# A change to a kernel

A Trainium2 kernel in raw Bass. Each change is traced through the code before it is run; then its result is given, and at the end why.

## The inputs

The reference program's inputs, by name, type and shape:

~~~text
x: float32 [4, 256, 48, 48]
L0_conv_w1: float32 [128, 256, 7, 7]
L0_conv_b1: float32 [128]
L0_conv_w2: float32 [49, 128, 1, 1]
L0_conv_b2: float32 [49]
L0_conv_bn_gamma: float32 [49]
L0_conv_bn_beta: float32 [49]
L0_conv_bn_mean: float32 [49]
L0_conv_bn_var: float32 [49]
L0_ffn_Wr: float32 [256, 8]
L0_ffn_br: float32 [8]
L0_ffn_W1: float32 [8, 256, 512]
L0_ffn_b1: float32 [8, 512]
L0_ffn_W2: float32 [8, 512, 256]
L0_ffn_b2: float32 [8, 256]
L0_ffn_gamma: float32 [256]
L0_ffn_beta: float32 [256]
~~~

## The kernel

This version passes the check below. Parts that the changes do not touch are left out, as marked.

~~~python
from contextlib import ExitStack
import concourse.bass as bass
from concourse import mybir
from concourse.bass import ds
ALU = mybir.AluOpType
ACT = mybir.ActivationFunctionType
F32 = mybir.dt.float32
F32R = mybir.dt.float32r
F16 = mybir.dt.float16
U32 = mybir.dt.uint32
AX = mybir.AxisListType
P = 128
B, C, HH, WW = 4, 256, 48, 48
KS = 7
ROWS = [3, 0, 1, 2, 4, 5, 6]
TAPS = KS * KS
SIDE = HH // 2
IMGS = B * 4
PIX = SIDE * SIDE
N = IMGS * PIX
SB = N // B
CC = C // P
CMID = 128
TR = 4
TT = TR * SIDE
NT = SIDE // TR
BI = IMGS // B
MO = 6
TILES = SIDE // MO
POINTS = [p for a in (1.0, 0.625, 1.5, 0.375, 3.0) for p in (a, -a)] + [0.0]
NP = len(POINTS) + 1
PAIRS = (NP - 2) // 2
ROWT = SIDE * TILES
BW = BI * ROWT
VCOLS = NP * TR * TILES
V_TURNS = CC * NT // 2
OG = 16
# ... lines 38 to 40 left out
EPAD = 66
# ... lines 42 to 48 left out
class Steps:
    def __init__(self, eng, sem, run, per, first=0):
        self.eng, self.sem, self.base, self.n = eng, sem, run * per, first
    def did(self, ins):
        self.n += 1
        ins.then_inc(self.sem, 1)
    def settle(self):
        after(self.eng, self.sem, self.base + self.n)
    def at(self, n):
# ... lines 58 to 77 left out
    data, taps, back = np.zeros((NP, NP)), np.zeros((NP, KS)), np.zeros(NP)
# ... lines 79 to 96 left out
    data = toom_tables()[0]
# ... lines 98 to 105 left out
def tap_table():
# ... lines 107 to 111 left out
    return t.reshape(OG * KS, NP * OG)
BROWS = 5
TB = BROWS * SIDE
NB = -(-SIDE // BROWS)
TL = PIX - (NB - 1) * TB
BLK = 3
R = KS // 2
EDGE = [w for w in range(SIDE) if w < R or w >= SIDE - R]
HHS = [(d, h) for d in (-1, 0, 1) for h in range(BROWS) if h - R < BROWS * (d + 1) and h + R >= BROWS * d]
XB = 3
SBANKS, OBANKS = 3, 3
EARLY = IMGS - BI
GROUPS = ((0, EARLY, 8), (EARLY, BI, SIDE))
EARLY_SLOTS = {(7, 0): 4, (7, 1): 4, (8, 0): 4, (8, 1): 4, (9, 0): 3, (9, 1): 3, (10, 0): 3, (10, 1): 3, (11, 0): 3, (11, 1): 2}
LATE_SLOTS = {8: 2, 9: 3, 10: 3, 11: 3}
TURN_AT = {2: 0, 4: 1, 5: 2, 6: 3}
STATS_AT = {8: 0, 11: 1, 14: 2}
SHIFTS = 64
T_SUMS = (NB + 1) // 2
T_STEPS = T_SUMS + 2 * NB + 2
# ... lines 132 to 147 stand in the diff
    OGS = CMID // OG
    PAIRS_OG = OGS // 2
    U_TURNS = PAIRS_OG * PIECES // 2
# ... lines 151 to 153 left out
    XBUFS = 3
    POOL_SET = 3
    BACK = [float(v) for v in toom_tables()[2]]
    with ExitStack() as ctx:
        def sb(name, shape, dt):
            return ctx.enter_context(nc.sbuf_tensor(name, shape, dt))
        def ps(name, shape):
            return ctx.enter_context(nc.psum_tensor(name, shape, F32))
        def sem(name):
            return ctx.enter_context(nc.semaphore(name))
        U = sb("U", [P, NP, 2, PIECES, CMID], F16)
# ... lines 165 to 171 stand in the diff
        Gt = sb("Gt", [OG * KS, NP * OG], F32)
        st = sb("st", [TT, 2, NT, 6], F32)
        mv = sb("mv", [TT, 2, NT, 2], F32)
        ve = sb("ve", [TT, 2, NT], F32)
        nmean = sb("nmean1", [TT, 2, NT], F32)
        shift = sb("shift1", [TT, 2, NT], F32)
        rstd = sb("rstd", [TT, 2, NT], F32)
# ... lines 179 to 185 stand in the diff
        ones = sb("ones", [P, P], F32)
        b1s = sb("b1s", [CMID, 1], F32)
        mags = sb("mags", [OG * KS, OGS], F32)
        sg = sb("sg", [P, PAIRS_OG, 4], F32)
        dg = sb("dg", [OG * KS, 2, OG * KS], F32)
        back_w = sb("back_w", [CMID, 1], F32)
# ... lines 192 to 198 stand in the diff
        UP = 2 * PIECES * CMID
        def spread_part(flat, at, d, imgs):
# ... lines 201 to 217 stand in the diff
        X = [Uf[0:TB, (X_FREE + s) * UP:(X_FREE + s) * UP + 2 * NB * C].rearrange("p (a t c) -> p a t c", a=2, t=NB) for s in range(XB)]
        small = [Uf[:, (X_FREE + s) * UP + 2 * NB * C:(X_FREE + s + 1) * UP].bitcast(F32) for s in range(2)]
        rs = small[0][0:TB, 0:2 * NB * IMGS].rearrange("p (b t w i) -> p b t w i", b=B, t=NB, w=2)
        at = 2 * NB * IMGS
        st2 = small[0][0:TB, at:at + 6 * NB].rearrange("p (t x) -> p t x", t=NB)
        mv2 = small[0][0:TB, at + 6 * NB:at + 8 * NB].rearrange("p (t x) -> p t x", t=NB)
        ve2, nmean2, mhalf2 = (small[0][0:TB, at + k * NB:at + (k + 1) * NB] for k in (8, 9, 10))
        shifts = small[0][:, at + 11 * NB:at + 11 * NB + B]
        sT = small[1][0:NB * 2 * BI, 0:2 * TB].rearrange("p (s x) -> p s x", s=2)
        pM = ps("pM", [P, 3, 512])
        pV = ps("pV", [P, 2, 512])
        pL = ps("pL", [P, 512])
        pA = ps("pA", [P, 2, 512])
        pC = pA[:, 1, :]
        spread_banks = [pV[:, 0, :], pV[:, 1, :], pL]
        par_loaded = sem("par_loaded")
# ... lines 234 to 242 left out
        u_turned = sem("u_turned")
# ... lines 244 to 247 left out
        w2_turned = sem("w2_turned")
# ... lines 249 to 257 left out
        m_ready = sem("m_ready")
# ... lines 259 to 264 left out
        aT_ready = sem("aT_ready")
        ahi_ready = sem("ahi_ready")
        alo_ready = sem("alo_ready")
# ... lines 268 to 274 stand in the diff
        set_up2 = sem("set_up2")
        pads_set = sem("pads_set")
        spread = sem("spread")
# ... lines 278 to 291 left out
        ITEMS = [(g, d, h, k) for g, (_, _, slot) in enumerate(GROUPS) for d, h in HHS for k in range(SIDE // slot)]
        NU, NE = len(ITEMS), sum(EARLY_SLOTS.values())
        def blocks_of(d, h):
            if d:
                return (1, NB - 1) if d < 0 else (0, NB - 1)
            return 0, NB if (NB - 1) * BROWS + h < SIDE else NB - 1
# ... lines 298 to 301 left out
        def items_of(slots, key, first):
            if key not in slots:
                return range(0)
            at = first + sum(v for k, v in slots.items() if k < key)
            return range(at, at + slots[key])
        def spread_to(hl, u):
            g, d, h, k = ITEMS[u]
            slot = GROUPS[g][2]
            at = h * SIDE + k * slot
# ... lines 311 to 317 left out
        def halves(dram, n, tile):
            at = n * PIX
# ... lines 320 to 329 left out
        def u_in(u):
            banks = pA if u % 2 else pM[:, 0:2]
            return banks[:, :, 0:BW].rearrange("p z (k n) -> p z k n", n=2 * OG)
# ... lines 333 to 335 left out
        def v_out(hl, m):
            n, c, g = v_place(m)
            return V[:, (n // BI) % 2, hl, :, c, n % BI, g * 2 * TR * TILES:(g + 1) * 2 * TR * TILES]
        def v_in(m):
            return pV[:, m % 2, 0:BW].rearrange("p (k x) -> p k x", k=NP)
# ... lines 341 to 346 left out
        def l_bank(b, i):
            return pV[:, 0, :] if b == B - 1 and i % 2 == 0 else pL
        def a_bank(b, i, h):
# ... lines 350 to 355 stand in the diff
        @block.sync
        def _(sp):
            def load_x(n):
# ... lines 359 to 362 left out
                src = xt[n * PIX:(n + 1) * PIX, :].rearrange("(t p) c -> p t c", p=TT)
                sp.dma_start(xa[:, s], src).then_inc(x_loaded[s], 16)
            def store_xn(n):
                s = n % XBUFS
                sp.wait_ge(xn_ready, n + 1)
                dst = xn_d[n * PIX:(n + 1) * PIX, :].rearrange("(t p) c -> p t c", p=TT)
# ... lines 369 to 375 stand in the diff
            sp.dma_start(Gt[:, :], tap_d).then_inc(tap_loaded, 16)
            sp.dma_start(ident[:, :], ident_d).then_inc(id_loaded, 16)
            for g in range(2):
                load_w(sp, g)
# ... lines 380 to 386 stand in the diff
            for i in range(BI):
                store_xn(i)
# ... lines 389 to 401 stand in the diff
            def load_xn(n):
                if n >= 2:
                    sp.wait_ge(xlo_ready, n - 1)
                else:
                    sp.wait_ge(m_ready, NP * (B - 1) + XN_FREE)
                for src, dst in halves(xn_d, n, xn[:, n % 2]):
                    sp.dma_start(dst, src).then_inc(xn_loaded[n % 2], 16)
            def load_x(n):
                if n >= 2:
                    sp.wait_ge(t_step, (n - 2) * T_STEPS + T_SUMS)
                else:
# ... lines 413 to 428 stand in the diff
                for n in range(2):
                    load(n)
            for dst, src in const_loads:
                sp.dma_start(dst, src).then_inc(c_loaded, 16)
            for n in range(2, 4):
                load_xn(n)
            for n in range(IMGS):
                if n + 2 < IMGS:
# ... lines 437 to 448 stand in the diff
        @block.gpsimd
        def _(pool):
            nc.gpsimd.memset(mhalf[:, :], -0.5).then_inc(set_up, 1)
            nc.gpsimd.memset(ones[:, :], 1.0).then_inc(set_up, 1)
            nc.gpsimd.memset(E[:, :, NT * TAPS:], 0.0).then_inc(set_up, 1)
            pool.wait_ge(set_up, POOL_SET)
            def rsqrt(n):
# ... lines 456 to 460 left out
                nc.gpsimd.tensor_tensor(shift[:, n % 2], nmean[:, n % 2], rstd[:, n % 2],
                                        ALU.mult).then_inc(rstd_step, 1)
            rsqrt(0)
            rsqrt(1)
            rsqrt(2)
            pool.wait_ge(bn_step, 1)
# ... lines 467 to 472 stand in the diff
                nc.gpsimd.tensor_tensor(rstd, ve2, mhalf2, ALU.pow).then_inc(rstd_step2, 1)
                pool.wait_ge(rstd_step2, 2 * n + 1)
                nc.gpsimd.tensor_tensor(shift, nmean2, rstd, ALU.mult).then_inc(rstd_step2, 1)
            def clear(g, part):
                nc.gpsimd.memset(A[g][part][:, :, :, 0:(BROWS - R) * SIDE], 0.0).then_inc(a_zeroed, 1)
# ... lines 478 to 486 stand in the diff
            for hl in range(2):
                clear(1, (1, hl))
            pool.wait_ge(set_up2, 1)
            for n in range(IMGS):
                scale(n)
        @block.scalar
        def _(act):
            def normalise_x(n):
                act.wait_ge(rstd_step, 2 * (n + 1))
                for t in range(NT):
                    last = nc.scalar.activation(xa[:, n % XBUFS, t, :], xa[:, n % XBUFS, t, :], ACT.Identity,
                                                bias=shift[:, n % 2, t:t + 1], scale=rstd[:, n % 2, t:t + 1])
                last.then_inc(xn_ready, 1)
            def magnitude(g):
# ... lines 501 to 503 left out
                nc.scalar.activation(spots[0:OG * KS, 0:KS * C // OG, :], wst[g].rearrange("p (r n) -> p r n", n=OG), ACT.Abs,
                                     accum_out=mags[:, g:g + 1]).then_inc(mag_ready, 1)
            def v_high(m):
                b = m // (BI * V_TURNS)
                act.wait_ge(v_turned, m + 1)
                if b >= 2:
                    act.wait_ge(m_ready, NP * (b - 1))
                nc.scalar.copy(v_out(0, m), v_in(m)).then_inc(vhi_ready, 1)
            def u_high(u):
                act.wait_ge(u_turned, u + 1)
                nc.scalar.copy(u_out(0, u), u_in(u)).then_inc(uhi_ready, 1)
            def copy_m(b, p):
                act.wait_ge(m_ready, NP * b + 2 * p + 1)
# ... lines 517 to 520 left out
                nc.scalar.activation(msb[:, p % 2, :], pM[:, (NP * b + 2 * p) % 3, 0:BW], ACT.Copy,
                                     scale=BACK[2 * p]).then_inc(m_copied, 1)
            def relu(b, i):
                act.wait_ge(y_step, (b + 1) * Y_STEPS)
                k = ydata[:, i * PIX:(i + 1) * PIX]
                nc.scalar.activation(k, k, ACT.Relu, bias=b1s[:, 0:1], scale=back_w[:, 0:1]).then_inc(k1_ready, 1)
            def exp(b, i):
                act.wait_ge(sm_step, shifted(b, i))
# ... lines 529 to 540 stand in the diff
                    act.wait_ge(pads_set, n + 1)
                if n < XB:
                    act.wait_ge(m_ready, NP * (B - 1) + X_FREE + n + 1)
                if n >= XB:
                    act.wait_ge(o_ready, T_SUMS * (n - XB + 1))
                nc.scalar.copy(X[n % XB][:, 0], xn[:, n % 2]).then_inc(xhi_ready, 1)
# ... lines 547 to 550 left out
            def store_stats(b):
                act.wait_ge(stats_taken, b + 1)
                rows = stat_d[2 * b:2 * b + 2, :].rearrange("w (i x) -> (w i) x", i=BI)
                act.dma_start(rows[:, 0:(NB - 1) * TB].rearrange("q (t p) -> t q p", p=TB),
                              sT[0:(NB - 1) * 2 * BI, b % 2, :]).then_inc(stats_stored[b % 2], 16)
                act.dma_start(rows[:, (NB - 1) * TB:], sT[(NB - 1) * 2 * BI:, b % 2, 0:TL]).then_inc(stats_stored[b % 2], 16)
            def spread_high(items):
                for u in items:
                    act.wait_ge(spread, u + 1)
                    if u == 0:
                        act.wait_ge(m_ready, NP * (B - 1))
                        act.wait_ge(a_zeroed, 2)
                    if u == NE:
                        act.wait_ge(m_ready, NP * B)
                        act.wait_ge(a_zeroed, 4)
                    nc.scalar.copy(spread_to(0, u), spread_from(u)).then_inc(ahi_spread, 1)
# ... lines 567 to 572 left out
            for pair in range(PAIRS_OG):
# ... lines 574 to 581 left out
                if pair == 1:
                    act.wait_ge(w2_turned, 2)
                    nc.scalar.copy(w2T[:, :], pL[:, 0:TAPS]).then_inc(w2_ready, 1)
# ... lines 585 to 628 left out
        def _(dve):
            tt, stt = nc.vector.tensor_tensor, nc.vector.scalar_tensor_tensor
# ... lines 631 to 646 left out
            def v_low(m):
                dve.wait_ge(vhi_ready, m + 1)
                tt(v_out(1, m), v_in(m), v_out(0, m), ALU.subtract).then_inc(vlo_ready, 1)
            def u_low(u):
                dve.wait_ge(uhi_ready, u + 1)
                tt(u_out(1, u), u_in(u), u_out(0, u), ALU.subtract).then_inc(u_ready, 1)
            def tap_scale(pair):
                if pair == 0:
                    dve.wait_ge(id_loaded, 16)
                for a in range(2):
                    dve.wait_ge(mag_ready, 2 * pair + a + 1)
                    nc.vector.tensor_scalar(dg[:, a, :], ident[0:OG * KS, 0:OG * KS], mags[:, 2 * pair + a:2 * pair + a + 1], None,
                                            ALU.mult).then_inc(mags_spread, 1)
# ... lines 660 to 675 left out
                if pair >= 2:
                    dve.wait_ge(u_turned, U_PAIR * (pair - 1))
# ... lines 678 to 683 left out
            def y_points(b, p, between=()):
                s = Steps(dve, y_step, b, Y_STEPS, 0 if p == 0 else 8 * p - 6)
                dve.wait_ge(m_copied, PAIRS * b + p + 1)
                dve.wait_ge(m_ready, NP * b + 2 * p + 2)
# ... lines 688 to 702 left out
            def y_end(b, which):
# ... lines 704 to 706 left out
                dve.wait_ge(m_ready, NP * b + k + 1)
                m = tiles_of(pM[:, (NP * b + k) % 3, 0:BW])
                s.did(stt(y[o], m, BACK[k], y[o], ALU.mult, ALU.add))
            def shift_logits(b, i):
                s = Steps(dve, sm_step, b, SM_STEPS, shifted(b, i) - b * SM_STEPS - 3)
                L = l_bank(b, i)[0:TT, 0:NT * TAPS].rearrange("p (t k) -> p t k", t=NT)
# ... lines 713 to 718 left out
                s.did(stt(Et[:, i], L, 0.0, mx[:, i, :, None].broadcast_to([TT, NT, TAPS]),
                          ALU.max, ALU.subtract))
                s.at(shifted(b, i) - b * SM_STEPS)
            def normalise(b, i):
# ... lines 723 to 728 left out
                s.did(nc.vector.tensor_scalar(sm[:, i, :], sm[:, i, :], ATT_SCALE, None, ALU.mult))
                s.settle()
                s.did(tt(Et[:, i], Et[:, i], sm[:, i, :, None].broadcast_to([TT, NT, TAPS]), ALU.mult))
                s.at(normed(b, i) - b * SM_STEPS)
            def a_low(b, i):
# ... lines 734 to 742 stand in the diff
                                        ALU.subtract).then_inc(xlo_ready, 1)
            def sums(n):
                s = Steps(dve, t_step, n, T_STEPS)
# ... lines 746 to 749 left out
                for u in range(T_SUMS):
                    dve.wait_ge(o_ready, T_SUMS * n + u + 1)
                    rows, end = rows_of(2 * u), min(2 * u + 2, NB)
                    s.did(nc.vector.scalar_tensor_tensor(
                        ts_[0:rows, n % 2, 2 * u:end, :].rearrange("p t c -> p (t c)"),
                        pM[0:rows, (T_SUMS * n + u) % OBANKS, 0:(end - 2 * u) * C], 1.0 / ATT_SCALE,
                        xr[0:rows, n % 2, 2 * u:end, :].rearrange("p t c -> p (t c)"), ALU.mult, ALU.add))
                s.at(T_SUMS)
            def statistics(n):
                s = Steps(dve, t_step, n, T_STEPS, T_SUMS)
                s.settle()
                for t in range(NB):
# ... lines 762 to 772 left out
            def take_stats(b):
# ... lines 774 to 776 left out
                nc.vector.tensor_copy(sT[:, b % 2, :], pA[0:NB * 2 * BI, 0, 0:TB]).then_inc(stats_taken, 1)
            def spread_low(items):
                for u in items:
                    dve.wait_ge(ahi_spread, u + 1)
                    nc.vector.tensor_tensor(spread_to(1, u), spread_from(u), spread_to(0, u),
                                            ALU.subtract).then_inc(alo_spread, 1)
            def set_pads():
                dve.wait_ge(m_ready, NP * (B - 1) + XN_FREE)
                for s in range(2):
                    nc.vector.memset(xn[96:TB, s, NB - 1, :], 0.0).then_inc(pads_set, 1)
# ... lines 787 to 791 left out
            for pair in range(PAIRS_OG):
# ... lines 793 to 800 left out
                if pair == 0:
                    dve.wait_ge(par_loaded, 16 * 7)
                    s = Steps(dve, bn_step, 0, BN_STEPS)
                    s.did(nc.vector.tensor_scalar(bnp[:, 5:6], bnp[:, 4:5], 1e-5, None, ALU.add))
                    s.did(tt(bnp[:, 0:1], bnp[:, 0:1], bnp[:, 3:4], ALU.subtract))
# ... lines 806 to 812 stand in the diff
                for k in range(NP):
                    m = V_TURNS * BI * (b + 1) + 2 * k
                    if b < B - 1:
# ... lines 816 to 818 left out
                    first = early_items(k, 0) if b == B - 1 else ()
                    if b == B - 1 and 1 <= k <= BI:
                        shift_logits(b - 1, k - 1)
                    if k % 2 == 0 and k > 0:
                        y_points(b, k // 2 - 1, first)
# ... lines 824 to 829 left out
                    if LN_SLOT.get(k) is not None and BI * (b + 1) + LN_SLOT[k] < IMGS:
# ... lines 831 to 849 left out
            nc.vector.memset(mv2[96:TB, NB - 1, :], 0.0).then_inc(pads_set, 1)
# ... lines 851 to 868 left out
            dve.wait_ge(tokens_summed, IMGS)
# ... lines 870 to 878 left out
            nc.vector.tensor_scalar(mean[:, :], mean[:, :], 1.0 / SB, None, ALU.mult).then_inc(mean_step, 1)
            dve.wait_ge(mean_step, 4)
        @block.tensor
        def _(pe):
            def turn_v(m):
# ... lines 884 to 888 left out
                for r in range(2):
                    last = nc.tensor.matmul(v_in(m)[:, :, r * TR * TILES:(r + 1) * TR * TILES],
                                            xa[:, n % XBUFS, 2 * g + r, c * P:(c + 1) * P], Td[:, :],
                                            start=True, stop=True)
                last.then_inc(v_turned, 1)
            def turn_u(u):
# ... lines 895 to 899 left out
                for z in range(2):
                    piece = 2 * (u % U_PAIR) + z
                    c, row = piece // KS, ROWS[piece % KS]
                    for a in range(2):
                        last = nc.tensor.matmul(u_in(u)[:, z, :, a * OG:(a + 1) * OG],
                                                wst[2 * pair + a][:, row * C + c * P:row * C + (c + 1) * P],
                                                Gs[:, pair % 2, :], start=True, stop=True)
                last.then_inc(u_turned, 1)
# ... lines 908 to 911 left out
            def product(b, k, piece, hi_u, hi_v, start, stop):
                c, d = piece // KS, ROWS[piece % KS] - KS // 2
                first, end = TILES * max(0, -d), TILES * min(SIDE, SIDE - d)
# ... lines 915 to 918 left out
            def conv(b, k, c):
# ... lines 920 to 933 left out
                for piece in range(c * KS, (c + 1) * KS):
                    for hi_u, hi_v in ((0, 0), (0, 1), (1, 0)):
                        last = product(b, k, piece, hi_u, hi_v, piece == 0 and hi_u + hi_v == 0,
                                       piece == PIECES - 1 and hi_u == 1)
                if c == CC - 1:
                    last.then_inc(m_ready, 1)
            def logits(b, i):
# ... lines 941 to 947 left out
                L = l_bank(b, i)[0:TT, 0:NT * TAPS]
                nc.tensor.matmul(L, ones[0:1, 0:TT], brow[:, :, :].rearrange("p t k -> p (t k)"),
                                 start=True, stop=False)
                for t in range(NT):
                    at = i * PIX + t * TT
                    last = nc.tensor.matmul(L[:, t * TAPS:(t + 1) * TAPS], ydata[:, at:at + TT], w2T[:, :],
                                            start=False, stop=(t == NT - 1))
                last.then_inc(logits_ready, 1)
            def turn_a(b, i):
# ... lines 957 to 959 left out
                    pe.wait_ge(sm_step, shifted(b, BI - 1))
                elif b == B - 1 and i == 3:
# ... lines 962 to 971 stand in the diff
            pe.wait_ge(set_up, POOL_SET)
            for j in range(V_TURNS):
                turn_v(j)
            bound(0)
            for pair in range(PAIRS_OG):
                for j in range(U_PAIR):
                    turn_u(U_PAIR * pair + j)
                    if j < V_TURNS and pair + 1 < BI:
                        turn_v(V_TURNS * (pair + 1) + j)
                    if j == SCALE_AT and pair + 1 < PAIRS_OG:
# ... lines 982 to 1004 stand in the diff
                g = 0 if n < EARLY else 1
                for u in range(T_SUMS):
# ... lines 1007 to 1009 left out
                    for t in range(2 * u, min(2 * u + 2, NB)):
                        terms = [(d, a, x) for d in (0, -1, 1) if 0 <= t + d < NB
                                 for a, x in ((0, 0), (0, 1), (1, 0))]
                        for k, (d, a, x) in enumerate(terms):
                            ki, ko = rows_of(t + d), rows_of(t) if d >= 0 else R * SIDE
                            last = nc.tensor.matmul(
                                pM[0:ko, (T_SUMS * n + u) % OBANKS, (t % 2) * C:(t % 2 + 1) * C],
                                A[g][d, a][0:ki, n - GROUPS[g][0], t if d >= 0 else t - 1, 0:ko], X[n % XB][0:ki, x, t + d, :],
                                start=(k == 0), stop=(k == len(terms) - 1))
                    last.then_inc(o_ready, 1)
            def turn_stats(b):
# ... lines 1021 to 1023 left out
                nc.tensor.transpose(pA[0:NB * 2 * BI, 0, 0:TB], rs[:, b].rearrange("p t w i -> p (t w i)"),
                                    ident[0:TB, 0:TB]).then_inc(stats_turned, 1)
            def sum_tokens(n):
                pe.wait_ge(rstd_step2, 2 * (n + 1))
                for c in range(CC):
                    at = c * IMGS + n
                    for t in range(NB):
                        rows = rows_of(t)
                        last = nc.tensor.matmul(pC[:, at:at + 1], ts_[0:rows, n % 2, t, c * P:(c + 1) * P],
                                                rs[0:rows, n // BI, t, 0, n % BI:n % BI + 1],
                                                start=(t == 0), stop=(t == NB - 1))
                last.then_inc(tokens_summed, 1)
            def sum_shifts(b):
                at = SHIFTS + NB * BI * b
                nc.tensor.matmul(pC[:, at:at + NB * BI].rearrange("p (t i) -> p t i", t=NB), ones[0:TB, :], rs[:, b, :, 1, :],
                                 start=True, stop=True).then_inc(shifts_summed, 1)
            for b in range(B):
                for k in range(NP):
                    for c in range(CC):
                        if b < B - 1:
                            turn_v(V_TURNS * BI * (b + 1) + 2 * k + c)
                        conv(b, k, c)
                        if b == B - 1 and c == 0 and 2 <= k < 2 + BI:
# ... lines 1047 to 1054 stand in the diff
                            for u in early_items(k, c):
                                spread_taps(u)
                    if b > 0 and k < BI:
# ... lines 1058 to 1062 left out
            pe.wait_ge(alo_ready, 2 * EARLY)
            pe.wait_ge(y_step, B * Y_STEPS)
            for n in range(IMGS):
                if n == EARLY:
# ... lines 1067 to 1069 left out
                    logits(B - 1, n)
                if n > 0:
                    sum_tokens(n - 1)
# ... lines 1073 to 1079 stand in the diff
                if n in STATS_AT:
                    turn_stats(STATS_AT[n])
                if n > BI and n % BI == 2:
                    sum_shifts(n // BI - 1)
            sum_tokens(IMGS - 1)
# ... lines 1085 to 1088 left out
CAPACITY = float(-(-N * 5 // (4 * EXPERTS)))
CT = 3
CN = CT * P
# ... lines 1092 to 1094 left out
TBUFS = CHUNKS
NBUFS = 3
# ... lines 1097 to 1099 left out
def ffn_phase(nc, mean, consts, t_d, stat_d, ew1, eb1, ew2, eb2, gamma, beta, out):
    ident, wrs, brs = consts
    with ExitStack() as ctx:
        def sb(name, shape, dt):
            return ctx.enter_context(nc.sbuf_tensor(name, shape, dt))
        def sem(name):
            return ctx.enter_context(nc.semaphore(name))
# ... lines 1107 to 1144 left out
        pT = ctx.enter_context(nc.psum_tensor("pT", [P, CC, 512], F32))
        pH = ctx.enter_context(nc.psum_tensor("pH", [P, 4, 512], F32))
        pY = ctx.enter_context(nc.psum_tensor("pY", [P, 2, 512], F32))
# ... lines 1148 to 1176 left out
        def _(sp):
# ... lines 1178 to 1230 left out
        def _(pool):
# ... lines 1232 to 1259 left out
        def _(act):
# ... lines 1261 to 1267 left out
            def split_w1(b):
                if not is_first(b):
                    act.wait_ge(h_ready, JB * CHUNKS * b)
                for k in range(TOPK):
                    act.wait_ge(w1_loaded[k], 16 * (b + 1))
                    nc.scalar.copy(w1h[:, k], w1r[:, k]).then_inc(w1hi_ready, 1)
# ... lines 1274 to 1280 left out
            def take_x(b, m):
# ... lines 1282 to 1285 left out
                nc.scalar.copy(xh[:, s], pT[:, :, 0:CN]).then_inc(xh_ready, 1)
            def gelus(b, m):
# ... lines 1288 to 1290 left out
                for j in range(JB):
# ... lines 1292 to 1294 left out
                    for dst in (gf[:, j % 2, :], gh[:, s, j, :]):
                        last = nc.scalar.activation(dst, pH[:, j % 4, 0:CN], ACT.Gelu,
                                                    bias=b1c[:, j // FB, j % FB:j % FB + 1])
                    last.then_inc(gelu_done, 1)
            def normalise(b, m):
# ... lines 1300 to 1304 left out
                for t in range(CT):
                    last = nc.scalar.activation(tnk[:, m % NBUFS, t, :], tk[:, m % TBUFS, t, :], ACT.Identity,
                                                bias=xs[:, m % TBUFS, 1, t:t + 1], scale=xs[:, m % TBUFS, 0, t:t + 1])
                last.then_inc(tn_made, 2)
# ... lines 1309 to 1334 left out
        def _(dve):
            tt, stt = nc.vector.tensor_tensor, nc.vector.scalar_tensor_tensor
# ... lines 1337 to 1372 left out
            def split_w1(b):
                for k in range(TOPK):
                    dve.wait_ge(w1hi_ready, TOPK * b + k + 1)
                    tt(w1l[:, k], w1r[:, k], w1h[:, k].bitcast(F32), ALU.subtract).then_inc(w1_step, 1)
# ... lines 1377 to 1387 left out
            def split_w2(b):
                for k in range(TOPK):
                    dve.wait_ge(w2hi_ready, 2 * b + k + 1)
                    stt(w2l[:, k], w2r[:, k], wbc[:, ds(TOPK * b + k, 1)], w2h[:, k].bitcast(F32),
                        ALU.mult, ALU.subtract).then_inc(w2_step, 1)
            def take_x(b, m):
                n, sl = CHUNKS * b + m, m % 2
                dve.wait_ge(xh_ready, n + 1)
                tt(xl[:, sl], pT[:, :, 0:CN], xh[:, sl].bitcast(F32), ALU.subtract).then_inc(xl_ready, 1)
            def split_hidden(b, m, blocks):
                n, sl = CHUNKS * b + m, m % 2
                for j in blocks:
                    dve.wait_ge(gelu_done, JB * n + j + 1)
                    tt(gl[:, sl, j, :], gf[:, j % 2, :], gh[:, sl, j, :].bitcast(F32),
                       ALU.subtract).then_inc(g_step, 1)
# ... lines 1403 to 1466 left out
        def _(pe):
# ... lines 1468 to 1481 left out
            def turn_x(b, m):
# ... lines 1483 to 1485 left out
                for c in range(CC):
                    for t in range(CT):
                        last = nc.tensor.transpose(pT[:, c, t * P:(t + 1) * P],
                                                   tnk[:, s, t, c * P:(c + 1) * P], ident[:, :])
                    last.then_inc(x_turned, 1)
            def layer1(b, m):
                n, s = CHUNKS * b + m, m % 2
                pe.wait_ge(xl_ready, n + 1)
                for j in range(JB):
# ... lines 1495 to 1500 left out
                    for i, (c, w, x) in enumerate(terms):
                        last = nc.tensor.matmul(pH[:, j % 4, 0:CN], w[:, k, c, f * P:(f + 1) * P], x[:, s, c, :],
                                                start=(i == 0), stop=(i == len(terms) - 1))
                    last.then_inc(h_ready, 1)
            def layer2(b, m):
# ... lines 1506 to 1509 left out
                for t in range(CT):
# ... lines 1511 to 1513 left out
                    for i, (j, g, w) in enumerate(terms):
                        last = nc.tensor.matmul(pY[:, (CT * m + t) % 2, 0:C], g[:, s, j, t * P:(t + 1) * P],
                                                w[:, j // FB, j % FB, :],
                                                start=(i == 0), stop=(i == len(terms) - 1))
                    last.then_inc(y_ready, 1)
# ... lines 1519 to 1527 left out
                    layer2(b, m)
            batch_loop(pe, body)
# ... lines 1530 to 1536 stand in the diff
        def sb(name, shape):
            return ctx.enter_context(nc.sbuf_tensor(name, shape, F32))
        mean = sb("mean", [P, CC * B])
        consts = ident, wrs, brs = sb("ident", [P, P]), sb("wrs", [P, CC, EXPERTS]), sb("brs", [1, EXPERTS])
        const_loads = [(wrs[:, :, :], wr.rearrange("(c p) e -> p c e", p=P)), (brs[:, :], br)]
        mix_phase(nc, xt, w1g, b1, w2, b2, bn_gamma, bn_beta, bn_mean, bn_var, ident_d, spread_d, data_d, tap_d, xn_d, attn_d, t_d, stat_d,
                  mean, ident, const_loads)
        ffn_phase(nc, mean, consts, t_d, stat_d, ew1, eb1, ew2, eb2, gamma, beta, out)
def kernel(**inputs):
    import numpy as np
    import concourse.bacc as bacc
    from concourse.bass_utils import run_bass_kernel_spmd
    a = {k: np.asarray(v) for k, v in inputs.items()}
    def parity_order(x):
        return x.reshape(B, C, SIDE, 2, SIDE, 2).transpose(0, 3, 5, 2, 4, 1)
    w1 = a["L0_conv_w1"].reshape(CMID // OG, OG, C, KS, KS)
    arrays = {
        "xt": parity_order(a["x"]).reshape(N, C),
        "w1g": w1.transpose(0, 1, 4, 3, 2).reshape(CMID * KS, KS * C),
# ... lines 1556 to 1584 left out
~~~

## The check

Each version is built for the chip and then run in the instruction-level simulator with its race detector on. The run must end, and the outputs must be finite and agree with the reference within bounds. A version can fail by a data race, a semaphore race, a deadlock, NaN or inf, wrong values, a read of memory that it has not written, or a refusal by the build. The simulator fills memory that was never written with NaN and refuses most reads of bytes that still belong to an earlier tile.

## Change 1, to the kernel above

~~~diff
--- before.py
+++ after.py
@@ -132,16 +132,19 @@
 def window(d, h, w):
     return TB * d - SIDE * (h - R) - (w - R)
 G0 = -min(window(d, h, SIDE - 1) for d, h in HHS)
-GW = G0 + max(window(d, h, 0) for d, h in HHS) + TB
+GW = G0 + max(window(d, h, 0) for d, h in HHS) + P
+LO = 64
+MAP = NB * TB
+FILED = IMGS - 2 * BI
 def spread_table():
     import numpy as np
-    g = np.zeros((2, TAPS, len(EDGE) + 1, GW), np.float16)
+    g = np.zeros((LO + TAPS, len(EDGE) + 1, GW), np.float16)
     for v, w in enumerate([SIDE // 2] + EDGE):
         for ki in range(KS):
             for kj in range(KS):
                 if 0 <= w + kj - R < SIDE:
-                    g[:, ki * KS + kj, v, SIDE * ki + kj + G0] = 1
-    return g.reshape(2 * TAPS, len(EDGE) + 1, GW)
+                    g[[ki * KS + kj, LO + ki * KS + kj], v, SIDE * ki + kj + G0] = 1
+    return g
 def mix_phase(nc, xt, w1g, b1, w2, b2, bn_gamma, bn_beta, bn_mean, bn_var, ident_d, spread_d, data_d, tap_d, xn_d, attn_d, t_d, stat_d,
               mean, ident, const_loads):
     PIECES = CC * KS
@@ -165,7 +168,7 @@
         V = sb("V", [P, 2, 2, NP, CC, BI, ROWT], F16)
         xall = sb("xa", [P, XBUFS, NT, C], F32)
         xa = xall[0:TT]
-        work = sb("work", [P, 15 * BW], F32)
+        work = sb("work", [P, 12 * BW + 2 * MAP], F32)
         E = sb("E", [TT, BI, NT * TAPS + EPAD - TAPS], F32)
         spare = sb("spare", [1, 1], F32)
         Td = sb("Td", [TT, VCOLS], F32)
@@ -179,7 +182,7 @@
         mhalf = sb("mhalf", [TT, NT], F32)
         mx = sb("mx", [TT, BI, NT], F32)
         sm = sb("sm", [TT, BI, NT], F32)
-        w2s = sb("w2s", [TAPS, CMID], F32)
+        w2s = E[0:TAPS, 0, 0:CMID]
         w2T = sb("w2T", [CMID, TAPS], F32)
         bnp = sb("bnp", [TAPS, 8], F32)
         brow = sb("brow", [1, NT, TAPS], F32)
@@ -192,7 +195,7 @@
         ydata = work[:, 0:6 * BW]
         sd = work[:, 6 * BW:10 * BW].rearrange("p (a s n) -> p a s n", a=2, s=2)
         msb = work[:, 10 * BW:12 * BW].rearrange("p (a n) -> p a n", a=2)
-        aTs = work[0:TAPS, 12 * BW:15 * BW].bitcast(F16).rearrange("p (i a n) -> p i a n", i=2, a=2)
+        aTs = work[0:TAPS, 12 * BW:].bitcast(F16).rearrange("p (i a n) -> p i a n", i=2, a=2)
         Uf = U[:, :, :, :, :].rearrange("p k a z n -> p (k a z n)")
         Vf = [V[:, s].rearrange("p b k c i n -> p (b k c i n)") for s in range(2)]
         xf = xall[:, :, :, :].rearrange("p s t c -> p (s t c)").bitcast(F16)
@@ -201,17 +204,18 @@
             nb, cols = (NB, TB) if d == 0 else (NB - 1, R * SIDE if d < 0 else TB)
             end = at + imgs * nb * cols
             return flat[0:TB, at:end].rearrange("p (n t o) -> p n t o", n=imgs, t=nb), end
-        A = [{}, {}]
+        A, ends = [{}, {}], {}
         for g, (_, imgs, _) in enumerate(GROUPS):
-            homes = ((Vf[0], (0, 0)), (Vf[0], (0, 1)), (Vf[0], (-1, 0)), (xf, (1, 0)), (xf, (-1, 1)), (Uf, (1, 1)))
-            ends = {}
+            homes = ((Vf[0], (0, 0)), (Vf[0], (0, 1)), (Vf[0], (-1, 0)), (Uf, (1, 0)), (Uf, (-1, 1)), (Uf, (1, 1)))
             for k, (flat, part) in enumerate(homes):
-                home = (0, 0, 0, 1, 1, 2)[k] if g == 0 else 3
+                home = (0, 0, 0, 2, 2, 2)[k] if g == 0 else 3
                 A[g][part], ends[home] = spread_part(flat if g == 0 else Vf[1], ends.get(home, 0), part[0], imgs)
         ts_ = Vf[1][0:TB, ends[3]:ends[3] + 4 * NB * C].bitcast(F32).rearrange("p (s t c) -> p s t c", s=2, t=NB)
-        aT = Uf[0:2 * TAPS, 2 * UP:2 * UP + N]
+        aT = [xf[:, 0:EARLY * MAP].rearrange("p (i x) -> p i x", i=EARLY),
+              Uf[:, ends[2]:ends[2] + BI * MAP].rearrange("p (i x) -> p i x", i=BI)]
+        assert ends[2] + BI * MAP <= 5 * UP
         at = 5 * UP + (GW * (len(EDGE) + 1) + 7) // 8 * 8
-        G = Uf[0:2 * TAPS, 5 * UP:5 * UP + GW * (len(EDGE) + 1)].rearrange("p (v x) -> p v x", x=GW)
+        G = Uf[0:LO + TAPS, 5 * UP:5 * UP + GW * (len(EDGE) + 1)].rearrange("p (v x) -> p v x", x=GW)
         xn = Uf[0:TB, at:at + 4 * NB * C].bitcast(F32).rearrange("p (s t c) -> p s t c", s=2, t=NB)
         xr = Uf[0:TB, at + 4 * NB * C:at + 8 * NB * C].bitcast(F32).rearrange("p (s t c) -> p s t c", s=2, t=NB)
         G_FREE, XN_FREE, XR_FREE, X_FREE = 6, -(-(at + 4 * NB * C) // UP), -(-(at + 8 * NB * C) // UP), NP - XB
@@ -268,7 +272,9 @@
         at_stored = [sem(f"at_stored{i}") for i in range(2)]
         g_loaded = sem("g_loaded")
         c_loaded = sem("c_loaded")
-        at_loaded = [sem(f"at_loaded{g}") for g in range(3)]
+        at_loaded = sem("at_loaded")
+        maps_cleared = sem("maps_cleared")
+        map_pads = sem("map_pads")
         xr_loaded = [sem(f"xr_loaded{s}") for s in range(2)]
         xn_loaded = [sem(f"xn_loaded{s}") for s in range(2)]
         a_zeroed = sem("a_zeroed")
@@ -350,6 +356,19 @@
             if b < B - 1:
                 return pA[:, h, :]
             return (pL, pV[:, 0, :])[h] if i == 2 else (pA[:, 0, :], pV[:, 1, :])[h]
+        def map_rows(flat, h):
+            if h == 0:
+                return flat.rearrange("p (r w t) -> p t r w", r=BROWS, t=NB)[:, 0:NB - 1]
+            return flat.rearrange("p (r w t) -> p t r w", r=BROWS, t=NB)[:, NB - 1, 0:TL // SIDE]
+        def map_to(n, hl, h):
+            if n < FILED:
+                return map_rows(aTs[:, n % 2, hl, :], h)
+            g = 0 if n < EARLY else 1
+            return map_rows(aT[g][hl * LO:hl * LO + TAPS, n - GROUPS[g][0], :], h)
+        def map_from(b, i, h):
+            if h == 0:
+                return a_bank(b, i, 0)[0:TAPS, 0:(NB - 1) * TB].rearrange("p (t r w) -> p t r w", t=NB - 1, w=SIDE)
+            return a_bank(b, i, 1)[0:TAPS, 0:TL].rearrange("p (r w) -> p r w", w=SIDE)
         def load_w(eng, g):
             eng.dma_start(wst[g], w1g[g * OG * KS:(g + 1) * OG * KS, :]).then_inc(w_loaded[g], 16)
         block = ctx.enter_context(nc.Block())
@@ -369,7 +388,7 @@
                 sp.dma_start(dst, xa[:, s]).then_inc(xn_stored[s], 16)
             def store_attn(n):
                 sp.wait_ge(alo_ready, 2 * (n + 1))
-                sp.dma_start(attn_d[:, :, n * PIX:(n + 1) * PIX], aTs[:, n % 2]).then_inc(at_stored[n % 2], 16)
+                sp.dma_start(attn_d[:, :, n * MAP:(n + 1) * MAP], aTs[:, n % 2]).then_inc(at_stored[n % 2], 16)
             load_x(0)
             sp.dma_start(Td[:, :], data_d).then_inc(tab_loaded, 16)
             load_x(1)
@@ -380,7 +399,7 @@
             load_x(2)
             for g in range(2, OGS):
                 load_w(sp, g)
-            sp.dma_start(w2s[:, :], w2).then_inc(par_loaded, 16)
+            sp.dma_start(w2s, w2).then_inc(par_loaded, 16)
             for k, v in enumerate((b2, bn_gamma, bn_beta, bn_mean, bn_var)):
                 sp.dma_start(bnp[:, k:k + 1], v).then_inc(par_loaded, 16)
             sp.dma_start(b1s[:, :], b1).then_inc(par_loaded, 16)
@@ -389,13 +408,10 @@
                 load_x(i + XBUFS)
             for b in range(B):
                 n, last = BI * (b + 1), BI * (b - 1)
-                if b == B - 1:
-                    for s in range(2):
-                        sp.wait_ge(at_stored[s], 16 * (EARLY - BI) // 2)
                 for i in range(BI):
                     if b < B - 1:
                         store_xn(n + i)
-                    if b > 0:
+                    if 0 < b < B - 1:
                         store_attn(last + i)
                     if n + i + XBUFS < IMGS:
                         load_x(n + i + XBUFS)
@@ -413,16 +429,14 @@
                     sp.wait_ge(m_ready, NP * (B - 1) + XR_FREE)
                 for src, dst in halves(xt, n, xr[:, n % 2]):
                     sp.dma_start(dst, src).then_inc(xr_loaded[n % 2], 16)
-            def load_maps(g, first, end):
-                for hl in range(2):
-                    sp.dma_start(aT[hl * TAPS:(hl + 1) * TAPS, first * PIX:end * PIX],
-                                 attn_d[:, hl, first * PIX:end * PIX]).then_inc(at_loaded[g], 16)
+            for s in range(2):
+                sp.wait_ge(at_stored[s], 16 * FILED // 2)
+            sp.wait_ge(maps_cleared, 1)
+            for hl in range(2):
+                sp.dma_start(aT[0][hl * LO:hl * LO + TAPS, 0:FILED, :],
+                             attn_d[:, hl, :].rearrange("k (i x) -> k i x", i=FILED)).then_inc(at_loaded, 16)
             sp.wait_ge(m_ready, NP * (B - 1) + G_FREE)
             sp.dma_start(G[:, :, :], spread_d).then_inc(g_loaded, 16)
-            load_maps(0, 0, EARLY - BI)
-            for s in range(2):
-                sp.wait_ge(at_stored[s], 16 * (EARLY // 2))
-            load_maps(1, EARLY - BI, EARLY)
             for s in range(XBUFS):
                 sp.wait_ge(xn_stored[s], 16 * len(range(s, IMGS, XBUFS)))
             for load in (load_xn, load_x):
@@ -437,12 +451,6 @@
                     load_x(n + 2)
                 if n + 4 < IMGS:
                     load_xn(n + 4)
-                if n in TURN_AT:
-                    store_attn(EARLY + TURN_AT[n])
-                if n == max(TURN_AT):
-                    for s in range(2):
-                        sp.wait_ge(at_stored[s], 16 * IMGS // 2)
-                    load_maps(2, EARLY, IMGS)
             for s in range(2):
                 sp.wait_ge(stats_stored[s], 32 * B // 2)
                 sp.wait_ge(t_stored[s], 16 * 2 * IMGS // 2)
@@ -467,6 +475,9 @@
             nc.gpsimd.tensor_tensor(bnp[:, 6:7], bnp[:, 5:6], mhalf[0:TAPS, 0:1], ALU.pow).then_inc(bn_rstd, 1)
             for n in range(3, IMGS):
                 rsqrt(n)
+                if n == BI:
+                    pool.wait_ge(u_turned, U_TURNS)
+                    nc.gpsimd.memset(aTs[:, :, :, MAP - SIDE * NB + NB - 1:MAP:NB], 0.0).then_inc(map_pads, 1)
             def scale(n):
                 rstd, shift = rs[:, n // BI, :, 0, n % BI], rs[:, n // BI, :, 1, n % BI]
                 pool.wait_ge(t_step, (n + 1) * T_STEPS)
@@ -478,9 +489,11 @@
             for s in range(XBUFS):
                 pool.wait_ge(xn_stored[s], 16 * len(range(s, IMGS, XBUFS)))
             pool.wait_ge(v_turned, V_TURNS * IMGS)
-            clear(0, (1, 0))
-            pool.wait_ge(m_ready, NP * (B - 1) + 2)
-            clear(0, (1, 1))
+            nc.gpsimd.memset(aT[0][32:LO], 0.0).then_inc(maps_cleared, 1)
+            pool.wait_ge(m_ready, NP * (B - 1) + G_FREE)
+            for hl in range(2):
+                clear(0, (1, hl))
+            nc.gpsimd.memset(aT[1][32:LO], 0.0).then_inc(maps_cleared, 1)
             pool.wait_ge(m_ready, NP * (B - 1) + X_FREE + 1)
             nc.gpsimd.memset(mhalf2, -0.5).then_inc(set_up2, 1)
             pool.wait_ge(m_ready, NP * B)
@@ -529,12 +542,15 @@
                 nc.scalar.activation(E[:, i, 0:NT * TAPS], E[:, i, 0:NT * TAPS], ACT.Exp).then_inc(exp_ready, 1)
             def a_high(b, i):
                 n = BI * b + i
-                if n >= 2:
+                if n == 0:
+                    act.wait_ge(map_pads, 1)
+                if n < FILED and n >= 2:
                     act.wait_ge(at_stored[n % 2], 16 * (n // 2))
+                if n >= FILED:
+                    act.wait_ge(maps_cleared, 1 if n < EARLY else 2)
                 for h in range(2):
                     act.wait_ge(aT_ready, 2 * n + h + 1)
-                    nc.scalar.copy(aTs[:, n % 2, 0, h * 3 * TT:(h + 1) * 3 * TT],
-                                   a_bank(b, i, h)[0:TAPS, 0:3 * TT]).then_inc(ahi_ready, 1)
+                    nc.scalar.copy(map_to(n, 0, h), map_from(b, i, h)).then_inc(ahi_ready, 1)
             def x_high(n):
                 act.wait_ge(xn_loaded[n % 2], 32 * (n // 2 + 1))
                 if n < 2:
@@ -734,9 +750,7 @@
                 n = BI * b + i
                 for h in range(2):
                     dve.wait_ge(ahi_ready, 2 * n + h + 1)
-                    cols = slice(h * 3 * TT, (h + 1) * 3 * TT)
-                    tt(aTs[:, n % 2, 1, cols], a_bank(b, i, h)[0:TAPS, 0:3 * TT], aTs[:, n % 2, 0, cols],
-                       ALU.subtract).then_inc(alo_ready, 1)
+                    tt(map_to(n, 1, h), map_from(b, i, h), map_to(n, 0, h), ALU.subtract).then_inc(alo_ready, 1)
             def x_low(n):
                 dve.wait_ge(xhi_ready, n + 1)
                 nc.vector.tensor_tensor(X[n % XB][:, 1], xn[:, n % 2], X[n % XB][:, 0],
@@ -806,7 +820,7 @@
                     dve.wait_ge(bn_rstd, 1)
                     s.did(tt(bnp[:, 7:8], bnp[:, 6:7], bnp[:, 1:2], ALU.mult))
                     s.settle()
-                    s.did(nc.vector.tensor_scalar(w2s[:, :], w2s[:, :], bnp[:, 7:8], None, ALU.mult))
+                    s.did(nc.vector.tensor_scalar(w2s, w2s, bnp[:, 7:8], None, ALU.mult))
                     s.did(stt(bnp[:, 0:1], bnp[:, 0:1], bnp[:, 7:8], bnp[:, 2:3], ALU.mult, ALU.add))
                     s.at(BN_STEPS)
             for b in range(B):
@@ -962,10 +976,10 @@
                     pe.wait_ge(alo_ready, 2 * (n - 1))
                 elif n > 0:
                     pe.wait_ge(alo_ready, 2 * n)
-                for h in range(2):
-                    for t in range(3):
-                        at = (3 * h + t) * TAPS
-                        last = nc.tensor.transpose(a_bank(b, i, h)[0:EPAD, t * TT:(t + 1) * TT],
+                for h, strips in enumerate((range(NT - 1), range(NT - 1, NT))):
+                    for t in strips:
+                        at = t * TAPS
+                        last = nc.tensor.transpose(a_bank(b, i, h)[0:EPAD, t % (NT - 1) * TT:(t % (NT - 1) + 1) * TT],
                                                    E[:, i, at:at + EPAD], ident[0:TT, 0:TT])
                     last.then_inc(aT_ready, 1)
             pe.wait_ge(tab_loaded, 16)
@@ -982,23 +996,22 @@
                         bound(pair + 1)
                 if pair == 0:
                     pe.wait_ge(bn_step, BN_STEPS)
-                    nc.tensor.transpose(pL[:, 0:TAPS], w2s[:, :], ident[0:TAPS, 0:TAPS]).then_inc(w2_turned, 1)
+                    nc.tensor.transpose(pL[:, 0:TAPS], w2s, ident[0:TAPS, 0:TAPS]).then_inc(w2_turned, 1)
                     nc.tensor.transpose(pL[0:1, P:P + TAPS], bnp[:, 0:1], ident[0:TAPS, 0:TAPS]).then_inc(w2_turned, 1)
             pe.wait_ge(w2_ready, 2)
             pe.wait_ge(u_ready, U_TURNS)
-            aTv = aT.rearrange("p (i x) -> p i x", i=IMGS)
             def spread_taps(u):
                 g, d, h, k = ITEMS[u]
-                (img, imgs, slot), (block_0, nb) = GROUPS[g], blocks_of(d, h)
+                (_, imgs, slot), (block_0, nb) = GROUPS[g], blocks_of(d, h)
                 if u >= SBANKS:
                     pe.wait_ge(alo_spread, u - SBANKS + 1)
                 for w in range(k * slot, (k + 1) * slot):
                     at = window(d, h, w) + G0
                     v = 1 + EDGE.index(w) if w in EDGE else 0
                     o = (w % slot) * imgs * nb
-                    first = block_0 * TB + h * SIDE + w % MO * TILES + w // MO
-                    last = nc.tensor.matmul(spread_banks[u % SBANKS][0:TB, o:o + imgs * nb], G[:, v, at:at + TB],
-                                            aTv[:, img:img + imgs, first:first + (nb - 1) * TB + 1:TB], start=True, stop=True)
+                    first = (h * SIDE + w % MO * TILES + w // MO) * NB + block_0
+                    last = nc.tensor.matmul(spread_banks[u % SBANKS][:, o:o + imgs * nb], G[:, v, at:at + P],
+                                            aT[g][0:LO + TAPS, :, first:first + nb], start=True, stop=True)
                 last.then_inc(spread, 1)
             def attend(n):
                 pe.wait_ge(xlo_ready, n + 1)
@@ -1047,8 +1060,8 @@
                             turn_a(b - 1, k - 2)
                         if b == B - 1 and (k, c) == min(EARLY_SLOTS):
                             pe.wait_ge(g_loaded, 16)
-                            pe.wait_ge(at_loaded[0], 32)
-                            pe.wait_ge(at_loaded[1], 32)
+                            pe.wait_ge(at_loaded, 32)
+                            pe.wait_ge(alo_ready, 2 * EARLY)
                             pe.wait_ge(sm_step, shifted(b - 1, BI - 1))
                             pe.wait_ge(vlo_ready, V_TURNS * IMGS)
                         if b == B - 1:
@@ -1073,7 +1086,6 @@
                 if n in TURN_AT:
                     turn_a(B - 1, TURN_AT[n])
                 if n == min(LATE_SLOTS):
-                    pe.wait_ge(at_loaded[2], 32)
                     pe.wait_ge(alo_ready, 2 * IMGS)
                 for u in late_items(n):
                     spread_taps(u)
@@ -1530,7 +1542,7 @@
 def program(nc, xt, w1g, b1, w2, b2, bn_gamma, bn_beta, bn_mean, bn_var, wr, br, ew1, eb1, ew2, eb2,
             gamma, beta, ident_d, spread_d, data_d, tap_d, out):
     xn_d = nc.dram_tensor("xn_scratch", (N, C), F32, kind="Internal").ap()
-    attn_d = nc.dram_tensor("attn_scratch", (TAPS, 2, N), F16, kind="Internal").ap()
+    attn_d = nc.dram_tensor("attn_scratch", (TAPS, 2, FILED * MAP), F16, kind="Internal").ap()
     t_d = nc.dram_tensor("t_scratch", (N, C), F32, kind="Internal").ap()
     stat_d = nc.dram_tensor("stat_scratch", (2 * B, SB), F32, kind="Internal").ap()
     with ExitStack() as ctx:
~~~

### Trace

1. Hunks in order.
- `GW` ends in `+ P`; new LO=64, MAP=600, FILED=8; table has 113 rows.
- `work` becomes `12*BW + 2*MAP`.
- `w2s` aliases `E[0:49, 0, 0:128]`.
- `aTs` is 2×2×600 f16.
- Three `A[0]` parts sit in `Uf`; `aT` splits into `xf` and `Uf` pieces; `G` has 113 partitions.
- One `at_loaded`; new `maps_cleared`, `map_pads`.
- `map_rows/to/from`: layout (r w t).
- `store_attn` has pitch MAP and runs for b=1,2 only.
- SP: one map load; late stores and waits removed.
- Pool: pad memset, two `aT` memsets, clears moved.
- `a_high`, `a_low`: new targets and waits.
- `turn_a`: strips split 5+1.
- `spread_taps`: K=113, M=128, new `first`.
- PE waits changed; `attn_d` shrinks.

2. Constants: SIDE=24, TT=96, NT=6, BW=384, TB=120, NB=5, TL=96, EARLY=12, UP=2·14·128=3584. `work` grows from 5760 to 5808 floats (+192 B) and `w2s` frees 512 B, a net shrink. `aTs` is 1200 floats = 2400 f16 = 2·2·600, so the rearrange divides. The semaphore count loses two and gains two.

3. Do the `Uf` regions collide? (1,0): 12·4·120=5760; (-1,1): 12·4·72=3456; (1,1): 5760; `ends[2]`=14976. `aT[1]` spans 14976..17376 ≤ 17920, so the assert holds. G0: d=-1, h=2, w=23 gives -120+24-20=-116. Maximum: d=1, h=2, w=0 gives 120+24+3=147. GW=116+147+128=391, and the largest window ends at 263+128=391. G takes 7·391=2737, ending at 20657 < 6·UP=21504, covered by `G_FREE`=6. `at`=17920+2744=20664; `xn` ends at 25784 (XN_FREE=8); `xr` ends at 30904 (XR_FREE=9) < 9·UP=32256, where `X` starts. `aT[0]` needs 7200 of the 9216 f16 in `xf`. The host declaration of `spread_d` is left out.

4. Is `w2s` overwritten before its transpose? The Pool memset covers `E[:, :, 294:]`, outside columns 0..127. The first printed write to image 0 of `E` is in `shift_logits`, which reads logits. Logits follow `pe.wait_ge(w2_ready, 2)`, and `w2_ready` follows `act.wait_ge(w2_turned, 2)`. The wait at the head of `shift_logits` is left out; it consumes the logits bank, which places it after that chain. `wst`, `Gs` and `spots` use 112 partitions and cannot be views of the 96-partition `E`.

5. Do the shapes of the map copy agree? `turn_a` h=0 writes strips 0..4 at columns 0..479 of one bank (≤512): image rows 0..19. h=1 writes strip 5 at `5 % 5`=0, columns 0..95: rows 20..23. `map_from` h=0 is [49,4,5,24] and `map_rows` h=0 is t 0..3, r 0..4, w: [49,4,5,24]. For h=1 both are [49,4,24] with t=4, r 0..3. A column c of row r in block t lands at (24r+c)·5+t. `first = (h*SIDE + w%MO*TILES + w//MO)*NB + block_0` reads nb consecutive t at that place, the same pixels the old stride-TB slice picked, in the same (image, block) order. `aT_ready` still gains two per image.

6. Who writes the slot r=4, t=4? In `aTs` the memset covers `484:600:5`, 24 elements at (96+c)·5+4, for both slots and halves, so `store_attn` reads only written bytes. `a_high` waits `map_pads` at n=0, and the store waits `alo_ready`, downstream of it. Images 8..15 are written straight into `aT`, where these pads are not written on partitions 0..31 and 64..112. Are they read? d=0, h=4: 20+4<24 is false, nb=4, t 0..3. d=-1 reads t 1..4 but only has h<3. d=1 reads t 0..3. No matmul addresses (4, ·, 4).

7. Partitions 49..63 of the moving operand `aT[g][0:113]`: `memset(aT[g][32:LO], 0.0)` zeroes them, and the table's rows there are zero, so no NaN enters the sum. The memset also touches partitions 32..48, which the high half overwrites. SP waits `maps_cleared` 1 before the load; ACT waits 1 for n=8..11 and 2 for n=12..15; DVE waits `ahi_ready`. The first memset overwrites `xa` only after all `xn_stored` counts and `v_turned`=96. The second, and both clears of `A[0]`, follow `m_ready` 36+6=42, past the last reader of `U` points 0..4. Part (-1,1) at 5760..9216 is written by `spread_low`, after `ahi_spread`, after `a_zeroed` 2.

8. Can the second increment meet the wait for `maps_cleared` 1? It is issued after `m_ready` 42, which PE reaches after `turn_a(2,1)` at k=3. The printed branch `pe.wait_ge(alo_ready, 2 * n)` asks 18, which needs `a_high` of image 8, which already passed that wait. The condition heading the if-chain is left out.

9. Operand legality. `a_low` has one PSUM input and one SBUF input, both from partition 0, and an SBUF output from partition 64 with 49 partitions and three free dims. The Trainium skill, "VectorE: DVE Perf Modes", ties the refusal and the hang to two SBUF inputs with different starts, and treats an output's start quadrant as separately tracked state. Only one SBUF input exists here. The Pool memsets are SBUF only. The spread matmul writes 128 partitions by at most 8·12·5=480 or 24·4·5=480 columns with `start=True` each; partitions 120..127 lie in a quadrant already written. f16 starts are element-aligned.

10. SP counts. `store_attn` runs for n=0..7, four per slot: 64 each, equal to `16*8//2`. ACT waits 16·(n//2) for n=2..7: 16, 16, 32, 32, 48, 48. Each next store on a slot follows `alo_ready` for that image, so one DMA is in flight per semaphore. The read of `attn_d` follows both 64s. Two loads give `at_loaded`=32, waited in full. They write images 0..7, disjoint from ACT's 8..11.

11. Removed waits. `at_loaded[1]` gives way to `alo_ready` 24, a value the old chain through `at_stored` already required at (7,0), so no new cycle forms. `at_loaded[2]` goes, and `alo_ready` 32 remains before the late spreads. The dropped `at_stored` waits belonged to the way of images 8..15 through `aTs` and `attn_d`, which no longer exists.

12. Deadlock through Pool? After `rsqrt(4)` Pool blocks on `u_turned` = U_TURNS=28. The set-up on PE turns only images 0..3 (`pair + 1 < BI`), needing `rsqrt` 0..3. Images from 5 on are normalised from the batch loop (`BI*(b+1) + LN_SLOT[k]`); ACT's ordering lines are left out. `maps_cleared` 1 needs batch-2 events only, and `a_high` of image 8 runs in batch 3. `a_zeroed` 2 needs conv k=5, and the first spread is at k=7. The G load follows the map load on SP, both resolvable before (7,0).

13. Weighing. No printed line gives an unordered access, an unwritten read or a cycle. The riskiest new access is the matmul read of `aT[0][0:113]` inside the old `xa` storage, closed by `memset(aT[0][32:LO], 0.0)`, the `maps_cleared` waits, the PE waits on `at_loaded` 32 and `alo_ready` 24, and `blocks_of` skipping the pad. Residual doubt lies in the partition-shifted DVE output and the unprinted orderings. The version is expected to pass.

Verdict before the run: it passes the check (chance of passing: 80 in 100).

### Result

The version failed with a data race.

~~~text
RaceCondition: Serialization hazard (Pool instruction with Q7 core 2 writing SBUF partitions 32-47 then Pool instruction with Q7 core 0 writing SBUF partitions 32-47): the earlier instruction is Pool instruction #45 and engine Pool is only synchronized with Pool instructions through #43 when the current instruction issues; two Q7 cores both reading, or both writing, the same 16 SBUF partitions at the same time can corrupt data and hang the Pool engine (seen on trn2 hardware). Make the Pool engine wait for the earlier instruction's completion before it issues the current one.
Earlier instruction:
I-367 :  PL Memset out=[dt.float16@U_set+9216:[[43008, 120], [120, 48], [1, 48]]] mode=Const constant=0  update:S[a_zeroed]++1
Current instruction:
I-368 :  PL Memset out=[dt.float16@U_set+1391232:[[43008, 32], [1, 2400]]] mode=Const constant=0  update:S[maps_cleared]++1
~~~

## Trying a fix

I-367 is `clear(0, (1, 1))`: offset 9216 in `U`, partitions 0 to 119, so its core 2 writes 32-47. I-368 is `nc.gpsimd.memset(aT[1][32:LO], 0.0)`: 1391232 = 32·43008 + 14976. Cores count from the start partition, so core 0 writes 32-47. No Pool wait stands between them, and #43 precedes #45. The change's `[32:LO]` sets this off; disjoint columns do not help.

The `mhalf2` memset has the converse hazard: it starts at partition 0 and follows `m_ready` 46, which does not await the second `maps_cleared`.

A repair can use completion waits or explicit drains on both sides, or the same core-to-partition mapping. Starting at partition 0 cures both pairs. The `aT[0]` memset is already ordered by `v_turned` and the `m_ready` 42 chain.

~~~diff
--- before.py
+++ after.py
@@ -494,5 +494,5 @@
             for hl in range(2):
                 clear(0, (1, hl))
-            nc.gpsimd.memset(aT[1][32:LO], 0.0).then_inc(maps_cleared, 1)
+            nc.gpsimd.memset(aT[1][0:LO], 0.0).then_inc(maps_cleared, 1)
             pool.wait_ge(m_ready, NP * (B - 1) + X_FREE + 1)
             nc.gpsimd.memset(mhalf2, -0.5).then_inc(set_up2, 1)
~~~

With start 0, cores 0 to 3 keep partitions 0-63 in the clears, this memset and `mhalf2`, so neither neighbouring pair shares partitions across cores. The extra partitions 0-31 lie in the same freed columns of `U`; `a_high` writes them only after `maps_cleared` 2. No count or space total changes. The remaining risk is a fault this one hid, such as the DVE output shifted to partition 64 or an ordering resting on left-out lines; passing remains more likely. Chance of passing: 77 in 100.

The patched version passed the check.

The run confirms that starting the `aT[1]` memset at partition 0 cures the reported fault on the simulator; the patched version was not run on a chip. It adds no wait and gives up no part of the change, only clearing partitions 0..31 too. The `mhalf2` hazard was never reported separately. `aT[0][32:LO]` still starts at 32; its order rests partly on left-out lines, and `[0:LO]` would suit it as well.

## Why change 1 failed

The rule, which comes from the message, is that two Q7 cores may not both read, or both write, the same 16 SBUF partitions at once. Here both write, and the bytes are disjoint. Before change 1 the printed Pool operands all started at partition 0, so each partition kept one core and needed no wait for this rule. The Trainium skill, "GPSIMD Engine Reference", agrees that consecutive Pool instructions are no barrier between cores. The message reports the harm as seen on trn2 hardware.

The trace in hindsight. Steps 7 and 9 passed over the fault. Step 7 wrote "The second, and both clears of `A[0]`, follow `m_ready` 36+6=42". That orders all three after PE's reads, but not among themselves. Step 9 said of these writes only "The Pool memsets are SBUF only."

No step compared the new memset's start partition with those of its Pool neighbours, although the diff prints `clear(0, (1, hl))` directly above it. The skill's warning about Q7 cores should have raised the question and lowered the 80.

Step 13's "No printed line gives an unordered access" is therefore false, and it named the wrong access as riskiest. The patched version bears out the regions of step 3 and the counts of step 10, which it left unchanged.

To carry over. When a change adds a GpSimd compute instruction whose SBUF operand starts at a different partition from those of other instructions on that engine, find where two cores would both read, or both write, the same 16 partitions, even if the bytes are disjoint. There the later instruction must be ordered after the earlier one's completion, directly or through another engine, and this holds for the instructions before the new one and for those after it. Where the bytes are disjoint, starting the operand at the same partition also serves, since each partition then keeps its core.
